# A change to a kernel

A Trainium2 kernel in raw Bass. Each change is traced through the code before it is run; then its result is given, and at the end why.

## The inputs

From the reference program:

~~~python
kernel_name = 'mk_prb_d1_jaxref_r8_ec2a3d'
~~~

The reference program's inputs, by name, type and shape:

~~~text
L0_attn_x: float32 [32, 256, 128]
L0_attn_w_down_q: float32 [64, 128]
L0_attn_w_down_kv: float32 [64, 128]
L0_attn_w_up_q: float32 [1024, 64]
L0_attn_w_up_k: float32 [1024, 64]
L0_attn_w_up_v: float32 [1024, 64]
L0_attn_w_out: float32 [128, 1024]
L0_attn_ln_scale: float32 [128]
L0_attn_ln_bias: float32 [128]
L0_ffn_W_fc: float32 [512, 128]
L0_ffn_W_proj: float32 [128, 512]
~~~

## The kernel

This version passes the check below.

~~~python
from contextlib import ExitStack
import numpy as np
import concourse.bass as bass
from concourse import mybir
F32 = mybir.dt.float32
F32R = mybir.dt.float32r
ALU = mybir.AluOpType
ACT = mybir.ActivationFunctionType
AXIS_X = mybir.AxisListType.X
B, S, D = 32, 256, 128
H, DH, L = 16, 64, 64
F = 512
P = 128
TT = S // P
PAIRS = H // 2
STEPS = B * PAIRS
UNROLL = 2
BODY = UNROLL * PAIRS
FC = F // P
LN_EPS = 1e-5
BETA, THRESHOLD, NUM_STEPS = 0.9, 1.0, 5
LEAD = {"project": 5, "add": 4, "split": 3, "scores": 2, "transpose": 1, "multiply": 0}
FIRST = -max(LEAD.values())
HEAD = 2
def done(n):
    return n + 1 + HEAD
def outside(n, end):
    return isinstance(n, int) and not 0 <= n < end
def spike_levels():
    f = np.float32
    def count(y):
        mem, fired, n = f(0), f(0), 0
        for _ in range(NUM_STEPS):
            mem = f(f(f(BETA) * mem) + y) - fired * f(THRESHOLD)
            fired = f(mem > f(THRESHOLD))
            n += int(fired)
        return n
    levels = []
    for k in range(NUM_STEPS):
        low, high = np.array([0.0, 4.0], f).view(np.int32)
        while high - low > 1:
            mid = np.int32((int(low) + int(high)) // 2)
            low, high = (mid, high) if count(mid.view(f)) <= k else (low, mid)
        levels.append(float(np.int32(low).view(f)))
    return levels
def build(nc, x, wup, wdown2, wkv_t, wv, wo_t, ln_cols, wfc_t, wproj_t, rope, ident, out):
    ctx = ExitStack()
    with ctx:
        def sb(name, shape, dt=F32):
            return ctx.enter_context(nc.sbuf_tensor(name, shape, dt))
        def pb(name, shape):
            return ctx.enter_context(nc.psum_tensor(name, shape, F32))
        def sem(name):
            return ctx.enter_context(nc.semaphore(name))
        wup_raw = sb("wup_raw", [P, 2, H * DH])
        wup_hi = sb("wup_hi", [P, 2, H * DH], F32R)
        wup_lo = sb("wup_lo", [P, 2, H * DH], F32R)
        wdown_sb = sb("wdown_sb", [P, 2, 2 * L])
        wkv_sb = sb("wkv_sb", [P, L])
        wv_sb = sb("wv_sb", [P, PAIRS, L])
        wo_sb = sb("wo_sb", [P, PAIRS, D])
        wvo_sb = sb("wvo_sb", [P, PAIRS, D])
        ln_sb = sb("ln_sb", [P, 2])
        wfc_sb = sb("wfc_sb", [P, F])
        wproj_sb = sb("wproj_sb", [P, FC, D])
        rope_sb = sb("rope_sb", [P, 2, 2, S])
        ident_sb = sb("ident_sb", [P, P])
        minus_half = sb("minus_half", [P, TT])
        x_sb = sb("x_sb", [P, 2, TT, D])
        xn_sb = sb("xn_sb", [P, 2, TT, D])
        z_sb = sb("z_sb", [P, TT, D])
        stats = sb("stats", [P, 2, TT, 6])
        moments = sb("moments", [P, 2, TT, 2])
        var_eps = sb("var_eps", [P, 2, TT])
        rstd = sb("rstd", [P, 2, TT])
        h_t = sb("h_t", [P, S])
        xn_t = sb("xn_t", [P, S])
        latent = sb("latent", [P, 2, 2, S], F32R)
        ckv = sb("ckv", [P, 2, TT, L])
        relu_sb = sb("relu_sb", [P, FC, S])
        hidden = sb("hidden", [P, FC, S])
        drive = sb("drive", [P, 2, TT * D])
        spikes = sb("spikes", [P, 2, TT * D])
        acc = sb("acc", [P, TT * D])
        out_sb = sb("out_sb", [P, 2, TT, D])
        cos_sin = sb("cos_sin", [P, 2, 2, 2, S])
        sin_sw = sb("sin_sw", [P, 2, 2, S])
        qk = sb("qk", [P, 2, 2, S])
        qk_hi = sb("qk_hi", [P, 2, 2, S], F32R)
        qk_lo = sb("qk_lo", [P, 2, 2, S], F32R)
        neg_max = sb("neg_max", [P, 2, 2, TT])
        den = sb("den", [P, 2, 2, TT])
        rden = sb("rden", [P, 2, 2, TT])
        prob = sb("prob", [P, 2, 2, TT, S])
        prob_t = sb("prob_t", [P, 2, 2, TT, S])
        rden_wide = sb("rden_wide", [P, 2, TT, 2, L])
        rden_rows = sb("rden_rows", [P, S])
        u_t = sb("u_t", [P, PAIRS, S])
        ps_qk = [pb(f"ps_qk{i}", [P, 2, S]) for i in range(2)]
        ps_s = [pb(f"ps_s{h}", [P, TT, S]) for h in range(2)]
        ps_t = [pb(f"ps_t{h}", [P, TT, S]) for h in range(2)]
        ps_u = pb("ps_u", [P, 512])
        ps_m = pb("ps_m", [P, 512])
        levels = spike_levels()
        w_first, w_later = sem("w_first"), sem("w_later")
        x_loaded = [sem(f"x_loaded{i}") for i in range(2)]
        stored = [sem(f"stored{i}") for i in range(2)]
        setup_dve = sem("setup_dve")
        setup_pool = sem("setup_pool")
        setup_pe = sem("setup_pe")
        dve_waited, pool_waited = sem("dve_waited"), sem("pool_waited")
        up_ready = sem("up_ready")
        rot_ready = sem("rot_ready")
        swapped = [sem(f"swapped{i}") for i in range(2)]
        rope_done = sem("rope_done")
        hi_ready, lo_ready = sem("hi_ready"), sem("lo_ready")
        s_ready = [sem(f"s_ready{h}") for h in range(2)]
        max_ready = [sem(f"max_ready{h}") for h in range(2)]
        exp_done = [sem(f"exp_done{h}") for h in range(2)]
        rden_ready = sem("rden_ready")
        wide_ready = sem("wide_ready")
        rows_mm, rows_ready = sem("rows_mm"), sem("rows_ready")
        t_ready = [sem(f"t_ready{h}") for h in range(2)]
        pt_ready = [sem(f"pt_ready{h}") for h in range(2)]
        u_ready = sem("u_ready")
        u_evac = sem("u_evac")
        stats1, aggr1 = sem("stats1"), sem("aggr1")
        eps1, rstd1 = sem("eps1"), sem("rstd1")
        xn_ready = sem("xn_ready")
        stats2, aggr2 = sem("stats2"), sem("aggr2")
        eps2, rstd2 = sem("eps2"), sem("rstd2")
        z_ready = sem("z_ready")
        tr_ready, tr_evac = sem("tr_ready"), sem("tr_evac")
        cc_ready = sem("cc_ready")
        latent_hi, latent_split = sem("latent_hi"), sem("latent_split")
        ckv_mm, ckv_ready = sem("ckv_mm"), sem("ckv_ready")
        fc_ready, relu_done, sq_done = sem("fc_ready"), sem("relu_done"), sem("sq_done")
        y_ready, drive_ready = sem("y_ready"), sem("drive_ready")
        res_ready = sem("res_ready")
        lif = sem("lif")
        out_ready, final_done = sem("out_ready"), sem("final_done")
        LIF_OPS = NUM_STEPS + 1
        by_engine = {
            "pe": [up_ready, rows_mm, *s_ready, *t_ready, u_ready, tr_ready, cc_ready, ckv_mm, fc_ready, y_ready,
                   out_ready],
            "dve": [rot_ready, *max_ready, rden_ready, wide_ready, u_evac, hi_ready, stats1, aggr1, xn_ready, stats2, aggr2,
                    z_ready, latent_hi, latent_split, lif, final_done],
            "act": [rows_ready, *exp_done, *pt_ready, tr_evac, ckv_ready, relu_done, drive_ready],
            "pool": [rope_done, lo_ready, eps1, rstd1, eps2, rstd2, sq_done, res_ready],
        }
        def start_counters(eng, who):
            for s in by_engine[who]:
                eng.sem_inc(s, HEAD)
        first_loads = [
            (ln_sb[:, :], ln_cols), (ident_sb[:, :], ident), (wdown_sb[:, :, :], wdown2),
            (wup_raw[0:L, :, :], wup), (wup_raw[L:P, :, :], wup), (wkv_sb[:, :], wkv_t),
            (rope_sb[:, :, :, :], rope),
        ]
        later_loads = [
            (wfc_sb[:, :], wfc_t), (wproj_sb[:, :, :], wproj_t), (wv_sb[:, :, :], wv), (wo_sb[:, :, :], wo_t),
        ]
        FIRST_LOADED, LATER_LOADED = 16 * len(first_loads), 16 * len(later_loads)
        x_v = x.rearrange("b (t p) d -> b p t d", p=P)
        out_v = out.rearrange("b (t p) d -> b p t d", p=P)
        block = ctx.enter_context(nc.Block())
        def run(eng, prologue, step):
            prologue()
            for s in range(BODY + FIRST, BODY):
                step(-1, s)
            with eng.Fori(0, B // UNROLL - 1) as i:
                for s in range(BODY):
                    step(i, s)
            for s in range(BODY):
                step(B // UNROLL - 1, s)
        @block.sync
        def _(sp):
            def load_x(n, par):
                sp.dma_start(x_sb[:, par, :, :], x_v[n]).then_inc(x_loaded[par], 16)
            def exchange(g, s):
                par = s % 2
                sp.wait_ge(rot_ready, done(g))
                for odd in range(2):
                    sp.dma_start(sin_sw[1 - odd::2, par, :, :], cos_sin[odd::2, par, 1, :, :])\
                        .then_inc(swapped[par], 16)
            def prologue():
                load_x(0, 0)
                for dst, src in first_loads:
                    sp.dma_start(dst, src).then_inc(w_first, 16)
                load_x(1, 1)
                for dst, src in later_loads:
                    sp.dma_start(dst, src).then_inc(w_later, 16)
            def step(i, s):
                g, b0, p = i * BODY + s, s // PAIRS, s % PAIRS
                b, ahead = i * UNROLL + b0, LEAD["project"]
                if not outside(g + ahead, STEPS):
                    exchange(g + ahead, s + ahead)
                if outside(b, B):
                    return
                if p == 0 and not outside(b + 2, B):
                    sp.wait_ge(res_ready, done(b))
                    load_x(b + 2, b0)
                if p == PAIRS - 1:
                    sp.wait_ge(final_done, done(b))
                    sp.dma_start(out_v[b], out_sb[:, b0, :, :]).then_inc(stored[b0], 16)
            run(sp, prologue, step)
            for par in range(2):
                sp.wait_ge(stored[par], 16 * (B // 2) + 16)
        @block.tensor
        def _(pe):
            def project(g, s, i):
                if s % PAIRS == 0:
                    pe.wait_ge(latent_split, done(i * UNROLL + s // PAIRS))
                pe.wait_ge(rot_ready, done(g - 2))
                cols = slice((s % PAIRS) * P, (s % PAIRS + 1) * P)
                for which in range(2):
                    bank, rhs = ps_qk[s % 2][:, which, :], latent[:, (s // PAIRS) % 2, which, :]
                    nc.tensor.matmul(bank, wup_hi[:, which, cols], rhs, start=True, stop=False)
                    last = nc.tensor.matmul(bank, wup_lo[:, which, cols], rhs, start=False, stop=True)
                last.then_inc(up_ready, 1)
            def scores(g, s, h):
                if h == 0:
                    pe.wait_ge(lo_ready, done(g))
                pe.wait_ge(exp_done[h], done(g - 1))
                rows, par = slice(h * DH, (h + 1) * DH), s % 2
                parts = ((qk_lo, qk_hi), (qk_hi, qk_lo), (qk_hi, qk_hi))
                for t in range(TT):
                    for n, (q, k) in enumerate(parts):
                        last = nc.tensor.matmul(ps_s[h][:, t, :], q[rows, par, 0, t * P:(t + 1) * P],
                                                k[rows, par, 1, :], start=(n == 0), stop=(n == len(parts) - 1))
                last.then_inc(s_ready[h], 1)
            def transpose_probs(g, s, h):
                pe.wait_ge(exp_done[h], done(g))
                pe.wait_ge(pt_ready[h], done(g - 1))
                for kt in range(TT):
                    for t in range(TT):
                        last = nc.tensor.transpose(ps_t[h][:, kt, t * P:(t + 1) * P],
                                                   prob[:, s % 2, h, t, kt * P:(kt + 1) * P], ident_sb[:, :])
                last.then_inc(t_ready[h], 1)
            def spread_reciprocals(g, s):
                pe.wait_ge(wide_ready, done(g))
                pe.wait_ge(u_evac, done(g - 1))
                for t in range(TT):
                    last = nc.tensor.transpose(ps_u[:, S + t * P:S + (t + 1) * P],
                                               rden_wide[:, s % 2, t, :, :].rearrange("p h l -> p (h l)"),
                                               ident_sb[:, :])
                last.then_inc(rows_mm, 1)
            def weigh_latents(g, s, i):
                for h in range(2):
                    pe.wait_ge(pt_ready[h], done(g))
                pe.wait_ge(rows_ready, done(g))
                if s % PAIRS == 0:
                    pe.wait_ge(ckv_ready, done(i * UNROLL + s // PAIRS))
                for kt in range(TT):
                    for h in range(2):
                        last = nc.tensor.matmul(ps_u[h * L:(h + 1) * L, 0:S], ckv[:, (s // PAIRS) % 2, kt, :],
                                                prob_t[:, s % 2, h, kt, :], start=(kt == 0), stop=(kt == TT - 1))
                last.then_inc(u_ready, 1)
            def transpose_inputs(n, par):
                pe.wait_ge(z_ready, done(n))
                pe.wait_ge(final_done, done(n - 2))
                for src, at in ((z_sb[:, :, :], 0), (xn_sb[:, par, :, :], S)):
                    for t in range(TT):
                        last = nc.tensor.transpose(ps_m[:, at + t * P:at + (t + 1) * P], src[:, t, :], ident_sb[:, :])
                last.then_inc(tr_ready, 1)
            def latents(n):
                pe.wait_ge(tr_evac, done(n))
                for which in range(2):
                    last = nc.tensor.matmul(ps_m[:, which * S:(which + 1) * S], wdown_sb[:, which, :], h_t[:, :],
                                            start=True, stop=True)
                last.then_inc(cc_ready, 1)
            def latents_by_token(n):
                pe.wait_ge(latent_split, done(n))
                for t in range(TT):
                    last = nc.tensor.matmul(ps_m[:, t * L:(t + 1) * L], h_t[:, t * P:(t + 1) * P], wkv_sb[:, :],
                                            start=True, stop=True)
                last.then_inc(ckv_mm, 1)
            def ffn_in(n, half):
                if isinstance(n, int) and n == 0:
                    pe.wait_ge(w_later, LATER_LOADED)
                if half == 0:
                    pe.wait_ge(ckv_ready, done(n))
                else:
                    pe.wait_ge(relu_done, done(2 * n))
                for j in range(2):
                    c = 2 * half + j
                    last = nc.tensor.matmul(ps_m[:, j * S:(j + 1) * S], wfc_sb[:, c * P:(c + 1) * P], xn_t[:, :],
                                            start=True, stop=True)
                last.then_inc(fc_ready, 1)
            def ffn_out(n):
                if isinstance(n, int) and n == 0:
                    pe.wait_ge(setup_dve, 3)
                pe.wait_ge(sq_done, done(2 * n + 1))
                for t in range(TT):
                    for c in range(FC):
                        last = nc.tensor.matmul(ps_m[:, t * D:(t + 1) * D], hidden[:, c, t * P:(t + 1) * P],
                                                wproj_sb[:, c, :], start=(c == 0), stop=(c == FC - 1))
                last.then_inc(y_ready, 1)
            def attention_out(b, g):
                pe.wait_ge(u_evac, done(g))
                if not outside(b + 1, B):
                    pe.wait_ge(drive_ready, done(b + 1))
                for t in range(TT):
                    for pair in range(PAIRS):
                        last = nc.tensor.matmul(ps_m[:, t * D:(t + 1) * D], u_t[:, pair, t * P:(t + 1) * P],
                                                wvo_sb[:, pair, :], start=(pair == 0), stop=(pair == PAIRS - 1))
                last.then_inc(out_ready, 1)
            def value_by_output():
                pe.wait_ge(w_later, LATER_LOADED)
                pe.wait_ge(relu_done, done(1))
                for half in range(2):
                    for j in range(PAIRS // 2):
                        pair = half * PAIRS // 2 + j
                        for h in range(2):
                            rows = slice(h * DH, (h + 1) * DH)
                            last = nc.tensor.matmul((ps_u, ps_m)[half][h * L:(h + 1) * L, j * D:(j + 1) * D],
                                                    wv_sb[rows, pair, :], wo_sb[rows, pair, :],
                                                    start=True, stop=True)
                last.then_inc(setup_pe, 1)
            def extras(b, g, b0, p):
                n, par = b + 1, (b0 + 1) % 2
                if p == PAIRS - 1 and not outside(b, B):
                    attention_out(b, g)
                if p == 5 and outside(b, B):
                    value_by_output()
                if outside(n, B):
                    return
                if p == 0:
                    transpose_inputs(n, par)
                elif p == 1:
                    latents(n)
                elif p == 2:
                    latents_by_token(n)
                elif p in (3, 4):
                    ffn_in(n, p - 3)
                elif p == 6:
                    ffn_out(n)
            def prologue():
                start_counters(pe, "pe")
                pe.wait_ge(w_first, FIRST_LOADED)
                transpose_inputs(0, 0)
                latents(0)
                latents_by_token(0)
            def step(i, s):
                g, b0, p = i * BODY + s, s // PAIRS, s % PAIRS
                for h in range(2):
                    if not outside(g + LEAD["transpose"], STEPS):
                        transpose_probs(g + LEAD["transpose"], s + LEAD["transpose"], h)
                    if not outside(g + LEAD["scores"], STEPS):
                        scores(g + LEAD["scores"], s + LEAD["scores"], h)
                    if h == 0 and not outside(g + LEAD["project"], STEPS):
                        project(g + LEAD["project"], s + LEAD["project"], i)
                    if h == 0 and not outside(g, STEPS):
                        weigh_latents(g, s, i)
                if not outside(g + LEAD["transpose"], STEPS):
                    spread_reciprocals(g + LEAD["transpose"], s + LEAD["transpose"])
                extras(i * UNROLL + b0, g, b0, p)
            run(pe, prologue, step)
        @block.scalar
        def _(act):
            def exponentials(g, s, h):
                act.wait_ge(max_ready[h], done(g))
                act.wait_ge(t_ready[h], done(g - 2))
                for t in range(TT):
                    last = nc.scalar.activation(prob[:, s % 2, h, t, :], ps_s[h][:, t, :], ACT.Exp,
                                                bias=neg_max[:, s % 2, h, t:t + 1],
                                                accum_out=den[:, s % 2, h, t:t + 1])
                last.then_inc(exp_done[h], 1)
            def copy_transposed(g, s, h):
                act.wait_ge(t_ready[h], done(g))
                act.wait_ge(u_ready, done(g - 2))
                nc.scalar.copy(prob_t[:, s % 2, h, :, :], ps_t[h][:, :, :]).then_inc(pt_ready[h], 1)
            def copy_rows(g):
                act.wait_ge(rows_mm, done(g))
                act.wait_ge(u_evac, done(g - 1))
                nc.scalar.copy(rden_rows[:, :], ps_u[:, S:2 * S]).then_inc(rows_ready, 1)
            def copy_inputs(n):
                act.wait_ge(tr_ready, done(n))
                act.wait_ge(w_first, FIRST_LOADED)
                nc.scalar.activation(h_t[:, :], ps_m[:, 0:S], ACT.Identity, bias=ln_sb[:, 1:2], scale=ln_sb[:, 0:1])
                nc.scalar.copy(xn_t[:, :], ps_m[:, S:2 * S]).then_inc(tr_evac, 1)
            def copy_latents(n, par):
                act.wait_ge(ckv_mm, done(n))
                nc.scalar.copy(ckv[:, par, :, :], ps_m[:, 0:TT * L].rearrange("p (t l) -> p t l", t=TT))\
                    .then_inc(ckv_ready, 1)
            def relu(n, half):
                act.wait_ge(fc_ready, done(2 * n + half))
                nc.scalar.activation(relu_sb[:, 2 * half:2 * half + 2, :],
                                     ps_m[:, :].rearrange("p (c s) -> p c s", c=2), ACT.Relu).then_inc(relu_done, 1)
            def copy_y(n, par):
                act.wait_ge(y_ready, done(n))
                nc.scalar.copy(drive[:, par, :], ps_m[:, 0:TT * D]).then_inc(drive_ready, 1)
            def prologue():
                start_counters(act, "act")
                copy_inputs(0)
                copy_latents(0, 0)
            def step(i, s):
                g, b0, p = i * BODY + s, s // PAIRS, s % PAIRS
                n, par = i * UNROLL + b0 + 1, (b0 + 1) % 2
                for h in range(2):
                    if not outside(g + LEAD["transpose"], STEPS):
                        copy_transposed(g + LEAD["transpose"], s + LEAD["transpose"], h)
                    if h == 1 and not outside(g + LEAD["transpose"], STEPS):
                        copy_rows(g + LEAD["transpose"])
                    if not outside(g + LEAD["scores"], STEPS):
                        exponentials(g + LEAD["scores"], s + LEAD["scores"], h)
                if not outside(n, B):
                    if p == 0:
                        copy_inputs(n)
                    elif p == 2:
                        copy_latents(n, par)
                    elif p in (3, 4):
                        relu(n, p - 3)
                    elif p == 6:
                        copy_y(n, par)
            run(act, prologue, step)
        @block.vector
        def _(dve):
            def rotate(g, s):
                dve.wait_ge(up_ready, done(g))
                dve.wait_ge(rope_done, done(g - 2))
                for which in range(2):
                    last = nc.vector.tensor_tensor(
                        cos_sin[:, s % 2, :, which, :],
                        ps_qk[s % 2][:, which, :].unsqueeze(1).to_broadcast([P, 2, S]),
                        rope_sb[:, which, :, :], ALU.mult)
                last.then_inc(rot_ready, 1)
            def row_max(g, s, h):
                dve.wait_ge(s_ready[h], done(g))
                dve.wait_ge(exp_done[h], done(g - 2))
                nc.vector.tensor_reduce(neg_max[:, s % 2, h, :], ps_s[h][:, :, :], AXIS_X, ALU.max,
                                        negate=True).then_inc(max_ready[h], 1)
            def reciprocals(g, s):
                for h in range(2):
                    dve.wait_ge(exp_done[h], done(g))
                dve.wait_ge(wide_ready, done(g - 2))
                nc.vector.reciprocal(rden[:, s % 2, :, :], den[:, s % 2, :, :]).then_inc(rden_ready, 1)
            def widen(g, s):
                dve.wait_ge(rden_ready, done(g))
                dve.wait_ge(rows_mm, done(g - 2))
                nc.vector.tensor_copy(rden_wide[:, s % 2, :, :, :],
                                      rden[:, s % 2, :, :].rearrange("p h t -> p t h").unsqueeze(3)
                                      .to_broadcast([P, TT, 2, L])).then_inc(wide_ready, 1)
            def leading(g, s):
                dve.wait_ge(rope_done, done(g))
                dve.wait_ge(s_ready[1], done(g - 2))
                nc.vector.tensor_copy(qk_hi[:, s % 2, :, :], qk[:, s % 2, :, :]).then_inc(hi_ready, 1)
            def divide_u(g, s, i):
                dve.wait_ge(u_ready, done(g))
                if s % PAIRS == 0:
                    dve.wait_ge(out_ready, done(i * UNROLL + s // PAIRS - 1))
                nc.vector.tensor_tensor(u_t[:, s % PAIRS, :], ps_u[:, 0:S], rden_rows[:, :], ALU.mult)\
                    .then_inc(u_evac, 1)
            def moments_of(n, par, which, i):
                src, st, ag = ((x_sb, stats1, aggr1), (xn_sb, stats2, aggr2))[which]
                if which == 0:
                    dve.wait_ge(x_loaded[par], 16 * (i + 1))
                    dve.wait_ge(aggr1, done(n - 1))
                else:
                    dve.wait_ge(xn_ready, done(n))
                    dve.wait_ge(aggr2, done(n - 1))
                for t in range(TT):
                    last = nc.vector.bn_stats(stats[:, which, t, :], src[:, par, t, :])
                last.then_inc(st, 1)
                dve.wait_ge(st, done(n))
                dve.wait_ge((xn_ready, z_ready)[which], done(n - 1))
                dve.sem_inc(dve_waited, 1)
                for t in range(TT):
                    last = nc.vector.bn_aggr(moments[:, which, t, :], stats[:, which, t, :])
                last.then_inc(ag, 1)
            def normalise(n, par, which):
                if which == 0:
                    dve.wait_ge(rstd1, done(n))
                    dve.wait_ge(res_ready, done(n - 2))
                    dve.wait_ge(tr_ready, done(n - 2))
                    src, dst, ready = x_sb[:, par, :, :], xn_sb[:, par, :, :], xn_ready
                else:
                    dve.wait_ge(rstd2, done(n))
                    dve.wait_ge(tr_ready, done(n - 1))
                    src, dst, ready = xn_sb[:, par, :, :], z_sb[:, :, :], z_ready
                for t in range(TT):
                    last = nc.vector.tensor_scalar(dst[:, t, :], src[:, t, :], moments[:, which, t, 0:1],
                                                   rstd[:, which, t:t + 1], ALU.subtract, ALU.mult)
                last.then_inc(ready, 1)
            def split_latents(n, par):
                dve.wait_ge(cc_ready, done(n))
                both = ps_m[:, :].rearrange("p (w s) -> p w s", w=2)
                nc.vector.tensor_copy(latent[:, par, :, :], both).then_inc(latent_hi, 1)
                dve.wait_ge(latent_hi, done(n))
                low = latent[L:P, par, :, :]
                nc.vector.tensor_tensor(low, both[L:P, :, :], low.bitcast(F32), ALU.subtract)\
                    .then_inc(latent_split, 1)
            def integrate(b, par, k):
                if k == 0:
                    dve.wait_ge(drive_ready, done(b))
                dve.wait_ge(lif, done(b * LIF_OPS + k - 1))
                if k == 0:
                    ins = nc.vector.tensor_scalar(spikes[:, 0, :], drive[:, par, :], levels[0], None, ALU.is_gt)
                elif k < NUM_STEPS:
                    ins = nc.vector.scalar_tensor_tensor(spikes[:, k % 2, :], drive[:, par, :], levels[k],
                                                         spikes[:, (k - 1) % 2, :], ALU.is_gt, ALU.add)
                else:
                    dve.wait_ge(res_ready, done(b))
                    ins = nc.vector.scalar_tensor_tensor(acc[:, :], spikes[:, (NUM_STEPS - 1) % 2, :],
                                                         1.0 / NUM_STEPS, acc[:, :], ALU.mult, ALU.add)
                ins.then_inc(lif, 1)
            def finish(b, par, i):
                dve.wait_ge(out_ready, done(b))
                dve.wait_ge(lif, done(b * LIF_OPS + LIF_OPS - 1))
                dve.wait_ge(stored[par], 16 * (i + 1))
                nc.vector.tensor_tensor(out_sb[:, par, :, :].rearrange("p t d -> p (t d)"), ps_m[:, 0:TT * D],
                                        acc[:, :], ALU.add).then_inc(final_done, 1)
            def prologue():
                start_counters(dve, "dve")
                for par in range(2):
                    dve.sem_inc(stored[par], 16)
                for which in range(2):
                    moments_of(0, 0, which, 0)
                    normalise(0, 0, which)
                dve.wait_ge(w_first, FIRST_LOADED)
                nc.vector.tensor_copy(wup_hi[:, :, :], wup_raw[:, :, :]).then_inc(setup_dve, 1)
                dve.wait_ge(setup_dve, 1)
                nc.vector.tensor_tensor(wup_lo[:, :, :], wup_raw[:, :, :], wup_hi[:, :, :].bitcast(F32),
                                        ALU.subtract).then_inc(setup_dve, 1)
                split_latents(0, 0)
            def copy_value_by_output():
                dve.wait_ge(setup_pe, 1)
                nc.vector.tensor_copy(wvo_sb[:, 0:PAIRS // 2, :], ps_u[:, :].rearrange("p (j d) -> p j d", d=D))
                nc.vector.tensor_copy(wvo_sb[:, PAIRS // 2:PAIRS, :],
                                      ps_m[:, :].rearrange("p (j d) -> p j d", d=D)).then_inc(setup_dve, 1)
            LIF_AT = [(0, 2), (2, 2), (2, 4), (4, 6), (6, 6), (6, 6), (6, 6), (6, 6)]
            assert LIF_AT[-1][1] == LIF_OPS
            def step(i, s):
                g, b0, p = i * BODY + s, s // PAIRS, s % PAIRS
                b = i * UNROLL + b0
                if not outside(g + LEAD["transpose"], STEPS):
                    reciprocals(g + LEAD["transpose"], s + LEAD["transpose"])
                if not outside(g + LEAD["split"], STEPS):
                    leading(g + LEAD["split"], s + LEAD["split"])
                if not outside(g + LEAD["transpose"], STEPS):
                    widen(g + LEAD["transpose"], s + LEAD["transpose"])
                if not outside(g + LEAD["scores"], STEPS):
                    row_max(g + LEAD["scores"], s + LEAD["scores"], 0)
                if not outside(g, STEPS):
                    divide_u(g, s, i)
                if not outside(g + LEAD["project"], STEPS):
                    rotate(g + LEAD["project"], s + LEAD["project"])
                if not outside(g + LEAD["scores"], STEPS):
                    row_max(g + LEAD["scores"], s + LEAD["scores"], 1)
                if not outside(b, B):
                    for k in range(*LIF_AT[p]):
                        integrate(b, b0, k)
                elif p == 6:
                    copy_value_by_output()
                if p == 1 and not outside(b + 1, B):
                    split_latents(b + 1, (b0 + 1) % 2)
                if p == PAIRS - 1 and not outside(b, B):
                    finish(b, b0, i)
                if not outside(b + 2, B):
                    if p == 4:
                        moments_of(b + 2, b0, 0, i + 1)
                    elif p == 5:
                        normalise(b + 2, b0, 0)
                        moments_of(b + 2, b0, 1, i + 1)
                    elif p == 6:
                        normalise(b + 2, b0, 1)
            run(dve, prologue, step)
        @block.gpsimd
        def _(pool):
            def add_rotated(g, s, i):
                pool.wait_ge(swapped[s % 2], (i * (BODY // 2) + s // 2 + 1) * 32)
                pool.wait_ge(lo_ready, done(g - 2))
                nc.gpsimd.tensor_tensor(qk[:, s % 2, :, :], cos_sin[:, s % 2, 0, :, :], sin_sw[:, s % 2, :, :],
                                        ALU.add).then_inc(rope_done, 1)
            def rest(g, s):
                pool.wait_ge(hi_ready, done(g))
                pool.wait_ge(s_ready[1], done(g - 2))
                nc.gpsimd.tensor_tensor(qk_lo[:, s % 2, :, :], qk[:, s % 2, :, :],
                                        qk_hi[:, s % 2, :, :].bitcast(F32), ALU.subtract).then_inc(lo_ready, 1)
            def inverse_std(n, which):
                ag, eps, rs = ((aggr1, eps1, rstd1), (aggr2, eps2, rstd2))[which]
                pool.wait_ge(ag, done(n))
                pool.wait_ge(rs, done(n - 1))
                pool.sem_inc(pool_waited, 1)
                nc.gpsimd.tensor_scalar(var_eps[:, which, :], moments[:, which, :, 1], LN_EPS, None, ALU.add)\
                    .then_inc(eps, 1)
                pool.wait_ge(eps, done(n))
                pool.wait_ge((xn_ready, z_ready)[which], done(n - 1))
                nc.gpsimd.tensor_tensor(rstd[:, which, :], var_eps[:, which, :], minus_half[:, :], ALU.pow)\
                    .then_inc(rs, 1)
            def residual(b, par):
                pool.wait_ge(final_done, done(b - 1))
                pool.wait_ge(xn_ready, done(b))
                nc.gpsimd.tensor_tensor(acc[:, :], x_sb[:, par, :, :].rearrange("p t d -> p (t d)"),
                                        xn_sb[:, par, :, :].rearrange("p t d -> p (t d)"), ALU.add)\
                    .then_inc(res_ready, 1)
            def square(n, half):
                pool.wait_ge(relu_done, done(2 * n + half))
                c = slice(2 * half, 2 * half + 2)
                nc.gpsimd.tensor_tensor(hidden[:, c, :], relu_sb[:, c, :], relu_sb[:, c, :], ALU.mult)\
                    .then_inc(sq_done, 1)
            def prologue():
                start_counters(pool, "pool")
                nc.gpsimd.memset(minus_half[:, :], -0.5).then_inc(setup_pool, 1)
                pool.wait_ge(setup_pool, 1)
                inverse_std(0, 0)
                inverse_std(0, 1)
            def step(i, s):
                g, b0, p = i * BODY + s, s // PAIRS, s % PAIRS
                b = i * UNROLL + b0
                if p == 0:
                    residual(b, b0)
                if not outside(g + LEAD["split"], STEPS):
                    rest(g + LEAD["split"], s + LEAD["split"])
                if not outside(g + LEAD["add"], STEPS):
                    add_rotated(g + LEAD["add"], s + LEAD["add"], i)
                if not outside(b + 2, B):
                    if p == 4:
                        inverse_std(b + 2, 0)
                    elif p == 5:
                        inverse_std(b + 2, 1)
                if not outside(b + 1, B) and p in (3, 4):
                    square(b + 1, p - 3)
            run(pool, prologue, step)
def rope_tables():
    base = 10000.0
    inv_freq = 1.0 / base ** (np.arange(0, DH, 2, dtype=np.float32) / DH)
    freqs = np.outer(np.arange(S, dtype=np.float32), inv_freq)
    cos = np.concatenate([np.cos(freqs), np.cos(freqs)], -1)[:, ::2]
    sin = np.concatenate([np.sin(freqs), np.sin(freqs)], -1)[:, ::2]
    d = np.arange(P) % DH
    sign = np.where(d % 2 == 0, -1.0, 1.0).astype(np.float32)[:, None]
    one = np.stack([cos[:, d // 2].T, sin[:, d // 2].T * -sign], 1).astype(np.float32)
    scale = np.float32(1.0 / np.sqrt(DH))
    return np.ascontiguousarray(np.stack([one * scale, one], 1))
def kernel(**inputs):
    import concourse.bacc as _bacc
    from concourse.bass_utils import run_bass_kernel_spmd as _run
    a = {k.replace("L0_", ""): np.asarray(v) for k, v in inputs.items()}
    dq, dkv = a["attn_w_down_q"].T, a["attn_w_down_kv"].T
    arrays = {
        "x": a["attn_x"],
        "wup": np.stack([a["attn_w_up_q"].T, a["attn_w_up_k"].T], 1),
        "wdown2": np.stack([np.concatenate([dq, dq], 1), np.concatenate([dkv, dkv], 1)], 1),
        "wkv_t": dkv,
        "wv": a["attn_w_up_v"].reshape(PAIRS, P, L).transpose(1, 0, 2),
        "wo_t": a["attn_w_out"].T.reshape(PAIRS, P, D).transpose(1, 0, 2),
        "ln_cols": np.stack([a["attn_ln_scale"], a["attn_ln_bias"]], 1),
        "wfc_t": a["ffn_W_fc"].T,
        "wproj_t": a["ffn_W_proj"].T.reshape(FC, P, D).transpose(1, 0, 2),
        "rope": rope_tables(),
        "ident": np.eye(P, dtype=np.float32),
    }
    nc = _bacc.Bacc("TRN2", target_bir_lowering=False, num_devices=1)
    ins, args = {}, []
    for name, v in arrays.items():
        v = np.ascontiguousarray(v)
        ins[f"in_{name}"] = v
        args.append(nc.dram_tensor(f"in_{name}", v.shape, mybir.dt.from_np(v.dtype), kind="ExternalInput").ap())
    args.append(nc.dram_tensor("out", (B, S, D), F32, kind="ExternalOutput").ap())
    build(nc, *args)
    r = _run(nc, [ins], core_ids=[0])
    return r.results[0]["out"]
~~~

## The check

Each version is built for the chip and then run in the instruction-level simulator with its race detector on. The run must end, and the outputs must be finite and agree with the reference within bounds. A version can fail by a data race, a semaphore race, a deadlock, NaN or inf, wrong values, a read of memory that it has not written, or a refusal by the build. The simulator fills memory that was never written with NaN and refuses most reads of bytes that still belong to an earlier tile. The race detector takes semaphore waits and drains, with what follows from them, as order. Queue order serves between TensorE's matmuls and transposes, except in the row-tile case below; on another engine it does not order a compute instruction's write after an earlier compute instruction's read, whatever the distance. It also counts as data races, when nothing orders them, two engines on one PSUM bank and 32-partition quadrant, reads included; two matmuls from different row tiles of one tiling mode into one bank and quadrant; and two Pool instructions in which different Q7 cores both read or both write the same 16 partitions, the cores being counted from each operand's start partition. A wait on an engine's compute instruction covers its earlier compute instructions. Most reads of SBUF or PSUM bytes last written under another tensor's name are refused, padding included.

## Change 1, to the kernel above

~~~diff
--- before.py
+++ after.py
@@ -55,13 +55,19 @@
         wup_raw = sb("wup_raw", [P, 2, H * DH])
         wup_hi = sb("wup_hi", [P, 2, H * DH], F32R)
         wup_lo = sb("wup_lo", [P, 2, H * DH], F32R)
-        wdown_sb = sb("wdown_sb", [P, 2, 2 * L])
+        wdown_raw = sb("wdown_raw", [P, 2, 2 * L])
+        wdown_hi = sb("wdown_hi", [P, 2, 2 * L], F32R)
+        wdown_lo = sb("wdown_lo", [P, 2, 2 * L], F32R)
         wkv_sb = sb("wkv_sb", [P, L])
         wv_sb = sb("wv_sb", [P, PAIRS, L])
         wo_sb = sb("wo_sb", [P, PAIRS, D])
-        wvo_sb = sb("wvo_sb", [P, PAIRS, D])
+        wvo_raw = sb("wvo_raw", [P, PAIRS, D])
+        wvo_hi = sb("wvo_hi", [P, PAIRS, D], F32R)
+        wvo_lo = sb("wvo_lo", [P, PAIRS, D], F32R)
         ln_sb = sb("ln_sb", [P, 2])
-        wfc_sb = sb("wfc_sb", [P, F])
+        wfc_raw = sb("wfc_raw", [P, F])
+        wfc_hi = sb("wfc_hi", [P, F], F32R)
+        wfc_lo = sb("wfc_lo", [P, F], F32R)
         wproj_sb = sb("wproj_sb", [P, FC, D])
         rope_sb = sb("rope_sb", [P, 2, 2, S])
         ident_sb = sb("ident_sb", [P, P])
@@ -73,8 +79,9 @@
         moments = sb("moments", [P, 2, TT, 2])
         var_eps = sb("var_eps", [P, 2, TT])
         rstd = sb("rstd", [P, 2, TT])
-        h_t = sb("h_t", [P, S])
-        xn_t = sb("xn_t", [P, S])
+        in_t = sb("in_t", [P, 2, S])
+        in_hi = sb("in_hi", [P, 2, S], F32R)
+        in_lo = sb("in_lo", [P, 2, S], F32R)
         latent = sb("latent", [P, 2, 2, S], F32R)
         ckv = sb("ckv", [P, 2, TT, L])
         relu_sb = sb("relu_sb", [P, FC, S])
@@ -95,7 +102,9 @@
         prob_t = sb("prob_t", [P, 2, 2, TT, S])
         rden_wide = sb("rden_wide", [P, 2, TT, 2, L])
         rden_rows = sb("rden_rows", [P, S])
-        u_t = sb("u_t", [P, PAIRS, S])
+        u_t = sb("u_t", [P, 2, S])
+        u_hi = sb("u_hi", [P, PAIRS - 1, S], F32R)
+        u_lo = sb("u_lo", [P, PAIRS - 1, S], F32R)
         ps_qk = [pb(f"ps_qk{i}", [P, 2, S]) for i in range(2)]
         ps_s = [pb(f"ps_s{h}", [P, TT, S]) for h in range(2)]
         ps_t = [pb(f"ps_t{h}", [P, TT, S]) for h in range(2)]
@@ -124,6 +133,7 @@
         pt_ready = [sem(f"pt_ready{h}") for h in range(2)]
         u_ready = sem("u_ready")
         u_evac = sem("u_evac")
+        u_leading, u_rest = sem("u_leading"), sem("u_rest")
         stats1, aggr1 = sem("stats1"), sem("aggr1")
         eps1, rstd1 = sem("eps1"), sem("rstd1")
         xn_ready = sem("xn_ready")
@@ -131,6 +141,8 @@
         eps2, rstd2 = sem("eps2"), sem("rstd2")
         z_ready = sem("z_ready")
         tr_ready, tr_evac = sem("tr_ready"), sem("tr_evac")
+        in_leading, in_rest = sem("in_leading"), sem("in_rest")
+        w_leading, w_rest = sem("w_leading"), sem("w_rest")
         cc_ready = sem("cc_ready")
         latent_hi, latent_split = sem("latent_hi"), sem("latent_split")
         ckv_mm, ckv_ready = sem("ckv_mm"), sem("ckv_ready")
@@ -145,19 +157,19 @@
                    out_ready],
             "dve": [rot_ready, *max_ready, rden_ready, wide_ready, u_evac, hi_ready, stats1, aggr1, xn_ready, stats2, aggr2,
                     z_ready, latent_hi, latent_split, lif, final_done],
-            "act": [rows_ready, *exp_done, *pt_ready, tr_evac, ckv_ready, relu_done, drive_ready],
-            "pool": [rope_done, lo_ready, eps1, rstd1, eps2, rstd2, sq_done, res_ready],
+            "act": [u_leading, in_leading, rows_ready, *exp_done, *pt_ready, tr_evac, ckv_ready, relu_done, drive_ready],
+            "pool": [u_rest, in_rest, rope_done, lo_ready, eps1, rstd1, eps2, rstd2, sq_done, res_ready],
         }
         def start_counters(eng, who):
             for s in by_engine[who]:
                 eng.sem_inc(s, HEAD)
         first_loads = [
-            (ln_sb[:, :], ln_cols), (ident_sb[:, :], ident), (wdown_sb[:, :, :], wdown2),
+            (ln_sb[:, :], ln_cols), (ident_sb[:, :], ident), (wdown_raw[:, :, :], wdown2),
             (wup_raw[0:L, :, :], wup), (wup_raw[L:P, :, :], wup), (wkv_sb[:, :], wkv_t),
             (rope_sb[:, :, :, :], rope),
         ]
         later_loads = [
-            (wfc_sb[:, :], wfc_t), (wproj_sb[:, :, :], wproj_t), (wv_sb[:, :, :], wv), (wo_sb[:, :, :], wo_t),
+            (wfc_raw[:, :], wfc_t), (wproj_sb[:, :, :], wproj_t), (wv_sb[:, :, :], wv), (wo_sb[:, :, :], wo_t),
         ]
         FIRST_LOADED, LATER_LOADED = 16 * len(first_loads), 16 * len(later_loads)
         x_v = x.rearrange("b (t p) d -> b p t d", p=P)
@@ -262,29 +274,35 @@
                     for t in range(TT):
                         last = nc.tensor.transpose(ps_m[:, at + t * P:at + (t + 1) * P], src[:, t, :], ident_sb[:, :])
                 last.then_inc(tr_ready, 1)
+            def three_passes(to, w_hi, w_lo, x_hi, x_lo, first=True, last=True):
+                nc.tensor.matmul(to, w_lo, x_hi, start=first, stop=False)
+                nc.tensor.matmul(to, w_hi, x_lo, start=False, stop=False)
+                return nc.tensor.matmul(to, w_hi, x_hi, start=False, stop=last)
             def latents(n):
-                pe.wait_ge(tr_evac, done(n))
+                if isinstance(n, int) and n == 0:
+                    pe.wait_ge(w_rest, 1)
+                pe.wait_ge(in_rest, done(n))
                 for which in range(2):
-                    last = nc.tensor.matmul(ps_m[:, which * S:(which + 1) * S], wdown_sb[:, which, :], h_t[:, :],
-                                            start=True, stop=True)
+                    last = three_passes(ps_m[:, which * S:(which + 1) * S], wdown_hi[:, which, :], wdown_lo[:, which, :],
+                                        in_hi[:, 0, :], in_lo[:, 0, :])
                 last.then_inc(cc_ready, 1)
             def latents_by_token(n):
                 pe.wait_ge(latent_split, done(n))
                 for t in range(TT):
-                    last = nc.tensor.matmul(ps_m[:, t * L:(t + 1) * L], h_t[:, t * P:(t + 1) * P], wkv_sb[:, :],
+                    last = nc.tensor.matmul(ps_m[:, t * L:(t + 1) * L], in_t[:, 0, t * P:(t + 1) * P], wkv_sb[:, :],
                                             start=True, stop=True)
                 last.then_inc(ckv_mm, 1)
             def ffn_in(n, half):
                 if isinstance(n, int) and n == 0:
-                    pe.wait_ge(w_later, LATER_LOADED)
+                    pe.wait_ge(w_rest, 2)
                 if half == 0:
                     pe.wait_ge(ckv_ready, done(n))
                 else:
                     pe.wait_ge(relu_done, done(2 * n))
                 for j in range(2):
                     c = 2 * half + j
-                    last = nc.tensor.matmul(ps_m[:, j * S:(j + 1) * S], wfc_sb[:, c * P:(c + 1) * P], xn_t[:, :],
-                                            start=True, stop=True)
+                    last = three_passes(ps_m[:, j * S:(j + 1) * S], wfc_hi[:, c * P:(c + 1) * P],
+                                        wfc_lo[:, c * P:(c + 1) * P], in_hi[:, 1, :], in_lo[:, 1, :])
                 last.then_inc(fc_ready, 1)
             def ffn_out(n):
                 if isinstance(n, int) and n == 0:
@@ -296,13 +314,19 @@
                                                 wproj_sb[:, c, :], start=(c == 0), stop=(c == FC - 1))
                 last.then_inc(y_ready, 1)
             def attention_out(b, g):
+                if isinstance(b, int) and b == 0:
+                    pe.wait_ge(w_rest, 3)
                 pe.wait_ge(u_evac, done(g))
+                pe.wait_ge(u_rest, done(g - 1))
                 if not outside(b + 1, B):
                     pe.wait_ge(drive_ready, done(b + 1))
                 for t in range(TT):
-                    for pair in range(PAIRS):
-                        last = nc.tensor.matmul(ps_m[:, t * D:(t + 1) * D], u_t[:, pair, t * P:(t + 1) * P],
-                                                wvo_sb[:, pair, :], start=(pair == 0), stop=(pair == PAIRS - 1))
+                    to, tokens = ps_m[:, t * D:(t + 1) * D], slice(t * P, (t + 1) * P)
+                    for pair in range(PAIRS - 1):
+                        three_passes(to, u_hi[:, pair, tokens], u_lo[:, pair, tokens], wvo_hi[:, pair, :],
+                                     wvo_lo[:, pair, :], first=(pair == 0), last=False)
+                    last = nc.tensor.matmul(to, u_t[:, (PAIRS - 1) % 2, tokens], wvo_raw[:, PAIRS - 1, :],
+                                            start=False, stop=True)
                 last.then_inc(out_ready, 1)
             def value_by_output():
                 pe.wait_ge(w_later, LATER_LOADED)
@@ -376,8 +400,22 @@
             def copy_inputs(n):
                 act.wait_ge(tr_ready, done(n))
                 act.wait_ge(w_first, FIRST_LOADED)
-                nc.scalar.activation(h_t[:, :], ps_m[:, 0:S], ACT.Identity, bias=ln_sb[:, 1:2], scale=ln_sb[:, 0:1])
-                nc.scalar.copy(xn_t[:, :], ps_m[:, S:2 * S]).then_inc(tr_evac, 1)
+                act.wait_ge(in_rest, done(n - 1))
+                act.wait_ge(ckv_mm, done(n - 1))
+                nc.scalar.activation(in_t[:, 0, :], ps_m[:, 0:S], ACT.Identity, bias=ln_sb[:, 1:2],
+                                     scale=ln_sb[:, 0:1])
+                nc.scalar.copy(in_t[:, 1, :], ps_m[:, S:2 * S]).then_inc(tr_evac, 1)
+                act.wait_ge(tr_evac, done(n))
+                act.wait_ge(fc_ready, done(2 * n - 1))
+                nc.scalar.copy(in_hi[:, :, :], in_t[:, :, :]).then_inc(in_leading, 1)
+            def leading_u(g, s, i):
+                if s % PAIRS == PAIRS - 1:
+                    act.sem_inc(u_leading, 1)
+                    return
+                act.wait_ge(u_evac, done(g))
+                if s % PAIRS == 0:
+                    act.wait_ge(out_ready, done(i * UNROLL + s // PAIRS - 1))
+                nc.scalar.copy(u_hi[:, s % PAIRS, :], u_t[:, s % 2, :]).then_inc(u_leading, 1)
             def copy_latents(n, par):
                 act.wait_ge(ckv_mm, done(n))
                 nc.scalar.copy(ckv[:, par, :, :], ps_m[:, 0:TT * L].rearrange("p (t l) -> p t l", t=TT))\
@@ -391,8 +429,12 @@
                 nc.scalar.copy(drive[:, par, :], ps_m[:, 0:TT * D]).then_inc(drive_ready, 1)
             def prologue():
                 start_counters(act, "act")
+                act.wait_ge(w_first, FIRST_LOADED)
+                nc.scalar.copy(wdown_hi[:, :, :], wdown_raw[:, :, :]).then_inc(w_leading, 1)
                 copy_inputs(0)
                 copy_latents(0, 0)
+                act.wait_ge(w_later, LATER_LOADED)
+                nc.scalar.copy(wfc_hi[:, :], wfc_raw[:, :]).then_inc(w_leading, 1)
             def step(i, s):
                 g, b0, p = i * BODY + s, s // PAIRS, s % PAIRS
                 n, par = i * UNROLL + b0 + 1, (b0 + 1) % 2
@@ -412,6 +454,11 @@
                         relu(n, p - 3)
                     elif p == 6:
                         copy_y(n, par)
+                if not outside(g, STEPS):
+                    leading_u(g, s, i)
+                elif p == 7:
+                    act.wait_ge(setup_dve, 3)
+                    nc.scalar.copy(wvo_hi[:, :, :], wvo_raw[:, :, :]).then_inc(w_leading, 1)
             run(act, prologue, step)
         @block.vector
         def _(dve):
@@ -446,9 +493,10 @@
                 nc.vector.tensor_copy(qk_hi[:, s % 2, :, :], qk[:, s % 2, :, :]).then_inc(hi_ready, 1)
             def divide_u(g, s, i):
                 dve.wait_ge(u_ready, done(g))
-                if s % PAIRS == 0:
+                dve.wait_ge(u_rest, done(g - 2))
+                if s % PAIRS == 1:
                     dve.wait_ge(out_ready, done(i * UNROLL + s // PAIRS - 1))
-                nc.vector.tensor_tensor(u_t[:, s % PAIRS, :], ps_u[:, 0:S], rden_rows[:, :], ALU.mult)\
+                nc.vector.tensor_tensor(u_t[:, s % 2, :], ps_u[:, 0:S], rden_rows[:, :], ALU.mult)\
                     .then_inc(u_evac, 1)
             def moments_of(n, par, which, i):
                 src, st, ag = ((x_sb, stats1, aggr1), (xn_sb, stats2, aggr2))[which]
@@ -524,8 +572,8 @@
                 split_latents(0, 0)
             def copy_value_by_output():
                 dve.wait_ge(setup_pe, 1)
-                nc.vector.tensor_copy(wvo_sb[:, 0:PAIRS // 2, :], ps_u[:, :].rearrange("p (j d) -> p j d", d=D))
-                nc.vector.tensor_copy(wvo_sb[:, PAIRS // 2:PAIRS, :],
+                nc.vector.tensor_copy(wvo_raw[:, 0:PAIRS // 2, :], ps_u[:, :].rearrange("p (j d) -> p j d", d=D))
+                nc.vector.tensor_copy(wvo_raw[:, PAIRS // 2:PAIRS, :],
                                       ps_m[:, :].rearrange("p (j d) -> p j d", d=D)).then_inc(setup_dve, 1)
             LIF_AT = [(0, 2), (2, 2), (2, 4), (4, 6), (6, 6), (6, 6), (6, 6), (6, 6)]
             assert LIF_AT[-1][1] == LIF_OPS
@@ -593,6 +641,20 @@
                 nc.gpsimd.tensor_tensor(acc[:, :], x_sb[:, par, :, :].rearrange("p t d -> p (t d)"),
                                         xn_sb[:, par, :, :].rearrange("p t d -> p (t d)"), ALU.add)\
                     .then_inc(res_ready, 1)
+            def rest_of_u(g, s):
+                pool.wait_ge(u_leading, done(g))
+                if s % PAIRS == PAIRS - 1:
+                    pool.sem_inc(u_rest, 1)
+                    return
+                nc.gpsimd.tensor_tensor(u_lo[:, s % PAIRS, :], u_t[:, s % 2, :], u_hi[:, s % PAIRS, :].bitcast(F32),
+                                        ALU.subtract).then_inc(u_rest, 1)
+            def rest_of_inputs(n):
+                pool.wait_ge(in_leading, done(n))
+                nc.gpsimd.tensor_tensor(in_lo[:, :, :], in_t[:, :, :], in_hi[:, :, :].bitcast(F32), ALU.subtract)\
+                    .then_inc(in_rest, 1)
+            def rest_of_weight(k, raw, hi, lo):
+                pool.wait_ge(w_leading, k)
+                nc.gpsimd.tensor_tensor(lo, raw, hi.bitcast(F32), ALU.subtract).then_inc(w_rest, 1)
             def square(n, half):
                 pool.wait_ge(relu_done, done(2 * n + half))
                 c = slice(2 * half, 2 * half + 2)
@@ -604,11 +666,16 @@
                 pool.wait_ge(setup_pool, 1)
                 inverse_std(0, 0)
                 inverse_std(0, 1)
+                rest_of_weight(1, wdown_raw[:, :, :], wdown_hi[:, :, :], wdown_lo[:, :, :])
+                rest_of_inputs(0)
+                rest_of_weight(2, wfc_raw[:, :], wfc_hi[:, :], wfc_lo[:, :])
             def step(i, s):
                 g, b0, p = i * BODY + s, s // PAIRS, s % PAIRS
                 b = i * UNROLL + b0
                 if p == 0:
                     residual(b, b0)
+                if not outside(g - 1, STEPS):
+                    rest_of_u(g - 1, s - 1)
                 if not outside(g + LEAD["split"], STEPS):
                     rest(g + LEAD["split"], s + LEAD["split"])
                 if not outside(g + LEAD["add"], STEPS):
@@ -618,8 +685,13 @@
                         inverse_std(b + 2, 0)
                     elif p == 5:
                         inverse_std(b + 2, 1)
-                if not outside(b + 1, B) and p in (3, 4):
-                    square(b + 1, p - 3)
+                if not outside(b + 1, B):
+                    if p == 1:
+                        rest_of_inputs(b + 1)
+                    elif p in (3, 4):
+                        square(b + 1, p - 3)
+                if isinstance(g, int) and g == -1:
+                    rest_of_weight(3, wvo_raw[:, :, :], wvo_hi[:, :, :], wvo_lo[:, :, :])
             run(pool, prologue, step)
 def rope_tables():
     base = 10000.0
~~~

### Trace

1. The hunks in order.
- Buffers: `wdown`, `wvo` and `wfc` become raw/hi/lo; `h_t` and `xn_t` become `in_t`, `in_hi`, `in_lo`; `u_t` shrinks to two slots, with `u_hi` and `u_lo` of seven pairs.
- Semaphores `u_leading`, `u_rest`, `in_leading`, `in_rest`, `w_leading`, `w_rest`. The `u_*` and `in_*` ones start at HEAD = 2.
- Loads go to `wdown_raw` and `wfc_raw`.
- PE: `three_passes`; `latents`, `ffn_in`, `attention_out` with new waits; the last pair stays fp32.
- ACT: `copy_inputs` with `in_hi`; `leading_u`; three weight copies.
- DVE: `divide_u` writes `u_t[:, s % 2, :]`; `wvo_raw` copies.
- Pool: `rest_of_u`, `rest_of_inputs`, `rest_of_weight`.

2. Space and operands. The growth is 2 KiB for wdown, 8 for wvo, 4 for wfc, 4 for the inputs and 8 for u (16 against 8). The total is near 150 KiB, below the roughly 208 KiB that the Trainium skill gives as usable. The Pool subtractions touch SBUF only. The F32R operands come from copies and subtractions with F32R outputs, like `qk_hi` and `qk_lo`. `three_passes` starts only its first matmul. In `attention_out` each column group finishes before the next starts, so a later `start=True` clears no open group's bits.

3. Input buffers. `copy_inputs(n)` waits `in_rest` done(n-1) and `ckv_mm` done(n-1), which cover the Pool, ACT and PE readers of the old `in_t`. `in_hi` waits `fc_ready` done(2n-1), the second half of n-1, and that also frees `in_lo`. At n = 0 these are done(-1) = 2, met by HEAD. `latents(n)` waits `in_rest` done(n). This closes.

4. Weight counters. `w_leading`: wdown gives 1. wfc follows `copy_latents(0)`, whose `ckv_mm` descends from `latents(0)` and so from `w_rest` 1. wvo follows `setup_dve` 3, which descends from `value_by_output`, after `relu_done` done(1), so after `ffn_in` and `w_rest` 2. Each increment is ordered after the last. ACT's branch `elif p == 7` is taken once, in the prologue at s = 15, g = -1, and Pool's `g == -1` meets it there.

5. Question: does `if isinstance(b, int) and b == 0: pe.wait_ge(w_rest, 3)` ever emit? `run` gives i = -1 for s = 11..15, then the `Fori` value, then i = 15. b = 0 occurs only with the `Fori` value, which is not a Python int, so the wait is missing. `attention_out` still waits `u_rest`, raised on Pool after `rest_of_weight(3)`; a wait on an engine's compute instruction covers its earlier compute instructions. The weights are covered by that.

6. Which trips call `rest_of_u`? The guard is `if not outside(g - 1, STEPS)`. In the prologue g - 1 is -6..-2, all outside. The first `Fori` trip has s = 0 and g symbolic, and `outside` returns False for a non-int. So `rest_of_u(g - 1, -1)` is emitted there, and on trip i = 0 it means index -1. Its s % PAIRS is (-1) % 8 = 7, so it waits `u_leading` done(-1) = 2, met by HEAD, and executes `pool.sem_inc(u_rest, 1)`.

7. Count `u_rest`. HEAD gives 2; the call for index -1 gives 3. `rest_of_u(0)` at g = 1 gives 4, index 5 gives 9, index 6 gives 10. But done(n) = n + 3, so done(6) = 9. Every `u_rest` wait is met one index early. `u_leading` has no such extra: `leading_u(g)` starts at g = 0 and its index 6 gives 9.

8. Does this break `divide_u(g)`, which waits `u_rest` done(g-2) before overwriting the slot that Pool and ACT read for g-2? Take g = 2: the value 3 is met by the index -1 call. Another path exists: DVE in that step first runs `leading(5)`, waiting `rope_done` done(5). Pool issues `add_rotated(5)` in its step 1, after `rest_of_u(0)`. So the Pool read, and the ACT copy it waited for, are covered. This consumer is safe.

9. Now `attention_out(0, 7)`. It waits `u_evac` done(7), `u_rest` done(6) = 9, and `drive_ready` done(1). Value 9 proves `rest_of_u(5)`, not `rest_of_u(6)`, yet the loop reads `u_hi[:, 6, tokens]` and `u_lo[:, 6, tokens]`. Search for another path: `rest_of_u(6)` runs at the head of Pool's step 7. PE's step 7 waits `lo_ready` done(9), issued in Pool's step 6; `rot_ready` done(10), which needs `rope_done` done(8); `exp_done` done(8) and `rows_ready` done(7), both from ACT's step 6 before `leading_u(6)`. `u_evac(7)` follows DVE's `leading(10)`, whose `rope_done` done(10) is again Pool's step 6. `drive_ready(1)` is ACT's p = 6 copy, before `leading_u(6)`. Nothing orders the pair-6 writes of `u_lo`, nor of `u_hi`, before these matmul reads. The same shift repeats for each batch, g = 15, 23 and so on.

10. The `sem_inc` calls. At pair 7 ACT raises `u_leading` with `act.sem_inc`, while the pair-6 copy raises it on completion. The Trainium skill says a sequencer increment may fire while an earlier engine instruction is in flight. ACT's step 7 waits (`t_ready`, `u_ready` done(6), `rows_mm`, `u_evac` done(7), `max_ready`) do not lead back to that copy. Pool's wait for 9 could, on that reading, be met by either increment. This is a second weakness. Whether the detector counts two increments from one engine this way is less settled than step 9.

11. Weighing. Values would probably come out right, since Pool's pair-6 subtraction usually lands before PE reaches pair 6. Build and progress look sound, as early waits cannot block. The missing order between `rest_of_u(6)` and `attention_out` holds on every schedule, and a detector built on waits should report it. A semaphore race on `u_leading` or `u_rest` is the nearest rival. The forecast is a data race on `u_lo` (or `u_hi`), pair 6.

Verdict before the run: it fails with a data race (chance of passing: 6 in 100).

### Result

The version failed with a data race.

~~~text
RaceCondition: Single-core race (core 0)
READ(u_lo) without proper synchronization with prior op WRITE(u_lo) which is Pool instruction #56, but this READ is only synchronized with Pool instructions through #55.
Prior Instruction I-4141 :  PL TensorTensor wait:S[u_leading]>=R[Pool_tmp_4066] out=[dt.float32r@u_lo_set+1536:[[1792, 128], [1, 256]]] in=[dt.float32@u_t_set:[[512, 128], [1, 256]], dt.float32@u_hi_set+1536:[[1792, 128], [1, 256]]] op=AluOpType.subtract  update:S[u_rest]++1
Current Instruction I-842 :  PE Matmult out=[dt.float32@ps_m_set:[[512, 128], [1, 128]]] in=[dt.float32r@wvo_hi_set+768:[[1024, 128], [1, 128]], dt.float32r@u_lo_set+1536:[[1792, 128], [1, 128]]] start_tensor_calc=False stop_tensor_calc=False tile_size=(128, 128) tile_position=(0, 0) 
~~~

## Trying a fix

Steps 6, 7 and 9 found it: `u_lo` offset 1536 in both operations is pair 6 times 256, and I-842 needs Pool #56 but has only #55. A repair must make `u_rest` start one lower. Step 10's `sem_inc` weakness is mended on both counters by waiting for the preceding index first.

~~~diff
--- before.py
+++ after.py
@@ -159,5 +159,5 @@
                     z_ready, latent_hi, latent_split, lif, final_done],
             "act": [u_leading, in_leading, rows_ready, *exp_done, *pt_ready, tr_evac, ckv_ready, relu_done, drive_ready],
-            "pool": [u_rest, in_rest, rope_done, lo_ready, eps1, rstd1, eps2, rstd2, sq_done, res_ready],
+            "pool": [in_rest, rope_done, lo_ready, eps1, rstd1, eps2, rstd2, sq_done, res_ready],
         }
         def start_counters(eng, who):
@@ -411,4 +411,5 @@
             def leading_u(g, s, i):
                 if s % PAIRS == PAIRS - 1:
+                    act.wait_ge(u_leading, done(g - 1))
                     act.sem_inc(u_leading, 1)
                     return
@@ -645,4 +646,5 @@
                 pool.wait_ge(u_leading, done(g))
                 if s % PAIRS == PAIRS - 1:
+                    pool.wait_ge(u_rest, done(g - 1))
                     pool.sem_inc(u_rest, 1)
                     return
@@ -663,4 +665,5 @@
             def prologue():
                 start_counters(pool, "pool")
+                pool.sem_inc(u_rest, HEAD - 1)
                 nc.gpsimd.memset(minus_half[:, :], -0.5).then_inc(setup_pool, 1)
                 pool.wait_ge(setup_pool, 1)
~~~

With a start of 1, index -1 brings `u_rest` to 2 and index 6 to 9, so done(6) covers the pair 6 writes. `divide_u(0)` waits for 1 and passes. The stricter waits lead back to ACT's step 6 and Pool's step 7 head, so no cycle appears. The added waits need only earlier increments of the same engine. A semaphore race elsewhere or the accuracy of the three passes near a spike level remains the main risk. Chance of passing: 77 in 100.

The patched version passed the check.

The run confirms the corrected count together with the two added waits; neither was tested alone, and the patched version was not run on a chip. It cures the fault and keeps the whole change. It gives up the freedom to raise the pair 7 counts while pair 6 work is in flight. "A repair must make `u_rest` start one lower" is too strong: waiting for `done(g)` in `attention_out` and `done(g - 1)` in `divide_u` would also match the old count.

## Why change 1 failed

The deciding rule is code arithmetic: a count proves an operation only if every increment below the threshold is accounted for. Before the change, DVE alone wrote `u_t`, and `attention_out` waited for it through `u_evac` at `done(g)`. A chip would be exposed too, since the Trainium skill says engines are ordered only by semaphores: PE could read stale `u_lo` (not run).

The trace in hindsight. The forecast was right, decided by steps 6, 7 and 9.

Step 8 is false in "This consumer is safe": it tests g = 2, and its path through `leading` ends once g + 3 leaves STEPS. At g = 254, `divide_u` waits `done(252)` = 255, which index 251 meets (3 + 252). No printed wait then orders Pool's read for index 252 before the slot is overwritten. The failing run stopped earlier and does not show this; the lower start in the patched version closes it.

The `sem_inc` doubt of step 10 is not settled by either result, since the patched version puts a wait before each bare increment at pair 7. The dead `w_rest` 3 guard of step 5 remains there, covered as that step says.

To carry over. When a guard such as `outside` lets every loop-variable index through, count the calls on the first trip, including index -1, and recompute each wait threshold from the increments that really occur.
